# A change to a kernel

A Trainium2 kernel in raw Bass. Each change is traced through the code before it is run; then its result is given, and at the end why.

## The inputs

From the reference program:

~~~python
kernel_name = 'mk_perceiver_d1_seqx_r4_843d24'
~~~

The reference program's inputs, by name, type and shape:

~~~text
x: float32 [32, 64, 256]
ctx_768: float32 [32, 1601, 192]
L0_xattn_Wq: float32 [256, 1024]
L0_xattn_Wkv: float32 [192, 2048]
L0_xattn_Wproj: float32 [1024, 256]
L0_xattn_bproj: float32 [256]
L0_attn_W_in: float32 [1024, 256]
L0_attn_conv_w: float32 [512, 4]
L0_attn_conv_b: float32 [512]
L0_attn_W_xproj: float32 [33, 512]
L0_attn_A_log: float32 [16]
L0_attn_D_param: float32 [512]
L0_attn_W_out: float32 [256, 512]
L0_ffn_gW1: float32 [256, 256]
L0_ffn_gb1: float32 [256]
L0_ffn_gW2: float32 [8, 256]
L0_ffn_gb2: float32 [8]
L0_ffn_eW1: float32 [8, 1024, 256]
L0_ffn_eb1: float32 [8, 1024]
L0_ffn_eW2: float32 [8, 256, 1024]
L0_ffn_eb2: float32 [8, 256]
~~~

## The kernel

This version passes the check below. Parts that the changes do not touch are left out, as marked.

~~~python
from contextlib import ExitStack
import numpy as np
import concourse.bass as bass
from concourse import mybir
F32 = mybir.dt.float32
F16 = mybir.dt.float16
ALU = mybir.AluOpType
ACT = mybir.ActivationFunctionType
AX_X = mybir.AxisListType.X
P = 128
B, T, C = 32, 64, 256
J, CTX = 1601, 192
H, DK = 16, 64
# ... lines 14 to 23 left out
DI, DS, DC = 512, 16, 4
KD = DI // P
XD = 2 * DS + 1
E, DFF = 8, 1024
FT = DFF // P
NST = 4 * FT
def bank(psum, i, n=512):
    return psum[:, 512 * i:512 * i + n]
class LayerNorm:
    def __init__(self, nc, ctx, tag, X, ident, psum, xT, nhalf, xn=None, room=None):
        def sb(name, shape):
            return ctx.enter_context(nc.sbuf_tensor(f"{tag}_{name}", shape, F32))
        def sem(name):
            return ctx.enter_context(nc.semaphore(f"{tag}_{name}"))
        self.X, self.ident, self.psum, self.xT, self.nhalf = X, ident, psum, xT, nhalf
# ... lines 39 to 52 left out
    def statistics(self, dve):
        st = self.stats
# ... lines 55 to 61 left out
        dve.tensor_tensor(self.mean[:, :], st[:, :, 1], st[:, :, 4], ALU.add).then_inc(self.stats_done, 1)
        dve.tensor_tensor(self.var[:, :], st[:, :, 2], st[:, :, 5], ALU.add).then_inc(self.stats_done, 1)
# ... lines 64 to 68 left out
        dve.scalar_tensor_tensor(self.diff[:, :], self.var[:, :], 1.0 / C, self.rstd[:, :], ALU.mult,
                                 ALU.add).then_inc(self.stats_done, 1)
        dve.wait_ge(self.stats_done, NPAIR + 6)
        dve.tensor_scalar(self.var[:, :], self.diff[:, :], EPS, None, ALU.add).then_inc(self.var_done, 1)
# ... lines 73 to 75 left out
    def pair_factors(self, dve, cols, done):
        st = self.stats
# ... lines 78 to 80 left out
        dve.tensor_tensor(mean, st[:, cols, 1], st[:, cols, 4], ALU.add).then_inc(self.stats_done, 1)
        dve.tensor_tensor(var, st[:, cols, 2], st[:, cols, 5], ALU.add).then_inc(self.stats_done, 1)
# ... lines 83 to 86 left out
        dve.scalar_tensor_tensor(diff, var, 1.0 / C, rstd, ALU.mult, ALU.add).then_inc(self.stats_done, 1)
        dve.wait_ge(self.stats_done, done + 6)
        dve.tensor_scalar(var, diff, EPS, None, ALU.add).then_inc(self.var_done, 1)
# ... lines 90 to 99 left out
    def turn(self, pe, g):
        pe.wait_ge(self.normed, 2 * g + 2)
        if g >= 4:
            pe.wait_ge(self.kept, g - 3)
        for n in range(2):
            for k in range(2):
                ins = pe.transpose(bank(self.psum, 4 + g % 4)[:, (2 * n + k) * P:(2 * n + k + 1) * P],
                                   self.xn[:, (2 * g + n) % self.slots, k * P:(k + 1) * P], self.ident[:, :])
        ins.then_inc(self.turned, 1)
    def keep(self, act, g):
        act.wait_ge(self.turned, g + 1)
        act.activation(self.xT[:, :, 2 * g * P:(2 * g + 2) * P].rearrange("p k (n t) -> p k n t", n=2),
                       bank(self.psum, 4 + g % 4).rearrange("p (n k t) -> p k n t", n=2, k=2),
                       ACT.Copy).then_inc(self.kept, 1)
class GateRoom:
    def __init__(self, Q0, sem):
# ... lines 116 to 124 left out
        self.rows = full[:, 1024:].rearrange("p (n c) -> p n c", c=C)
        self.hT = full[:, 0:2048]
        self.eb2r = full[:, 1024:1024 + C]
# ... lines 128 to 130 left out
        self.cols = half[:, 4096:6144]
        self.wrow = [half[:, 6144 + 512 * h:6656 + 512 * h] for h in range(4)]
def halves_by_column(pool, nat, cols, st, room):
# ... lines 134 to 136 left out
        ins = pool.tensor_copy(v[:, h, 0], nat[:, h])
    ins.then_inc(room.hi_cut, 1)
    pool.wait_ge(room.hi_cut, st + 1)
    for h in range(4):
        ins = pool.tensor_tensor(v[:, h, 1], nat[:, h], v[:, h, 0], ALU.subtract)
# ... lines 142 to 147 left out
class StateSpaceWeights:
# ... lines 149 to 161 left out
    def load(self, nc, sp, a, n):
        if n == 0:
            sp.dma_start(self.Win, a["WinT"].rearrange("(k p) n -> p k n", p=P)).then_inc(self.loaded, 16)
        elif n == 1:
            sp.dma_start(self.Wx, a["Wx"].rearrange("(k p) n -> p k n", p=P)).then_inc(self.loaded, 16)
            sp.dma_start(self.spread, a["spread"]).then_inc(self.loaded, 16)
        elif n == 2:
# ... lines 169 to 176 left out
def build(nc, a, out):
    with ExitStack() as top:
        def sem(name):
            return top.enter_context(nc.semaphore(name))
# ... lines 181 to 185 left out
        psum = top.enter_context(nc.psum_tensor("psum", [P, 8 * 512], F32))
        X = sb("X", [P, NPAIR, C])
# ... lines 188 to 190 left out
        XS = nc.dram_tensor("x_rows", (B * T, C), F32, kind="Internal").ap()
# ... lines 192 to 198 left out
def attention(nc, a, sem, tensor_in, psum, X, ident, nhalf, xT, Q0, ss):
    with ExitStack() as ctx:
# ... lines 201 to 205 left out
        Wp16 = sb("Wp16", [P, 2, HP, C], F16)
        qT = sb("qT", [P, HP, 2, PAIR_TOK], F16)
        Q = [Q0, sb("Q1", [P, 4, 2, H * T], F16)]
# ... lines 209 to 228 left out
        bpr = sb("bpr", [P, C])
        Wk32 = Q[1][:, :, :, :].rearrange("p s b n -> p (s b n)").bitcast(F32)
        WvS = Wk32[:, 0:HP * 3 * P].rearrange("p (g s n) -> p g s n", g=HP, s=3)
        Wpr = yN[1][:, :, :].rearrange("p n c -> p (n c)")[:, 0:2 * HP * C].bitcast(F32).rearrange("p (g c) -> p g c", g=HP)
# ... lines 233 to 238 left out
        XN2 = [v.bitcast(F32)[:, 0:9 * C].rearrange("p (n c) -> p n c", c=C)
# ... lines 240 to 247 left out
        CHUNKS = [(max(0, 512 * c - SB), min(J, 512 * (c + 1) - SB)) for c in range(4)]
        psP = bank(psum, 4, C)
        psT = bank(psum, 5)
        psO = bank(psum, 6)
        psM = bank(psum, 7)
        wk_flat = WkD[:, :, :, :, :].rearrange("p w g h n -> p w (g h n)")
        CUTS = HP // 2
        def fold_bank(n):
            return bank(psum, 4 + n % 3).rearrange("p (g c) -> p g c", c=C)
# ... lines 257 to 293 left out
        def place(G):
            p, t = divmod(G, 16)
            b, tt = divmod(t, HP)
# ... lines 297 to 299 left out
        def loaded_by(K):
            return 16 * sum(transfers(k % PIECES) for k in range(K % RING, K + 1, RING))
        def half_cols(part):
            return slice(0, JH) if part % 2 == 0 else slice(JH, J)
        block = ctx.enter_context(nc.Block())
        @block.sync
        def _(sp):
            def load(K):
                be, part = divmod(K, PIECES)
# ... lines 309 to 315 left out
                elif part < 4:
# ... lines 317 to 319 left out
                elif part < 7:
                    m = 4 * (part - 4)
                    sp.dma_start(s[:, 0:4 * CTX].rearrange("p (m c) -> p m c", c=CTX), yn[:, m:m + 4, :]).then_inc(done, 16)
                else:
                    rest = a["ctxR"][be]
                    for cols in (slice(0, CTX), slice(CTX, 2 * CTX)):
# ... lines 326 to 333 left out
            for g in (0, 4):
                if g:
                    load(0)
                for h2 in range(2):
                    for half in (slice(0, DK), slice(DK, P)):
# ... lines 339 to 355 left out
            for G in range(NT + BEHIND + 1):
# ... lines 357 to 370 left out
                elif G < NT - 4:
# ... lines 372 to 377 left out
        def _(pool):
            def cut(K):
                be, part = divmod(K, PIECES)
# ... lines 381 to 388 left out
                if part < 4:
# ... lines 390 to 395 left out
                    else:
                        pool.tensor_copy(T_[:, 1, cols], v).then_inc(hi_cut, 1)
                        pool.wait_ge(hi_cut, K + 1)
                        low = slice(C1, P) if part == 2 else slice(0, C1)
# ... lines 400 to 402 left out
                elif part < 7:
# ... lines 404 to 419 left out
            factor(ln, 1, slice(0, 2))
# ... lines 421 to 423 left out
            for G in range(NT):
                p, t = divmod(G, 16)
                if t == 8:
# ... lines 427 to 429 left out
                    pool.tensor_tensor(X[:, p, :], X[:, p, :], bpr[:, :], ALU.add).then_inc(x_biased, 1)
                if G == 7:
                    factor(ln, 2, slice(2, NPAIR))
                if G == NT - 6:
                    factor(ln2, 1, slice(0, NPAIR - 1))
# ... lines 435 to 440 left out
            factor(ln2, 2, slice(NPAIR - 1, NPAIR))
        @block.tensor
        def _(pe):
            def q_half(pair, half, ps=psM):
                for g in range(4):
                    for n, (w, x, k) in enumerate([(0, 0, 0), (0, 0, 1), (0, 1, 0), (0, 1, 1), (1, 0, 0), (1, 0, 1)]):
                        ins = pe.matmul(ps[:, g * P:(g + 1) * P],
                                        Wq16[:, w, k, (4 * half + g) * P:(4 * half + g + 1) * P],
                                        xh[:, x, k, pair % 2 * PAIR_TOK:(pair % 2 + 1) * PAIR_TOK],
                                        start=(n == 0), stop=(n == 5))
                ins.then_inc(q_done, 1)
            def qk_group(g, ps=psM):
                for c in range(2):
                    for h2 in range(2):
                        for w in range(2):
                            ins = pe.matmul(ps[:, (2 * c + h2) * P:(2 * c + h2 + 1) * P],
# ... lines 457 to 459 left out
            def score(G):
# ... lines 461 to 469 left out
                for c in (0, 3, 1, 2):
                    lo, hi = CHUNKS[c]
                    rows = slice(0, C1) if c < 2 else slice(C1, P)
                    pe.matmul(psS[:, lo:hi], Q[p % 2][rows, 3, b, tt * P:(tt + 1) * P], yT[b][rows, 1, lo:hi],
                              start=True, stop=False)
                for c in range(4):
                    lo, hi = CHUNKS[c]
                    for n, (q, y) in enumerate([(0, 0), (1, 1), (0, 2), (2, 0)]):
                        ins = pe.matmul(psS[:, lo:hi], Q[p % 2][:, q, b, tt * P:(tt + 1) * P],
                                        yT[b][:, y, lo:hi], start=False, stop=(n == 3))
# ... lines 480 to 497 left out
            def values(n):
                p, half = divmod(n, 2)
                for i in range(2):
                    pe.wait_ge(o_turned[i], 8 * (16 * p + HP + 4 * half + 4))
                for j in range(4):
                    g = 4 * half + j
                    for i, (s, w, part) in enumerate([(0, 0, 0), (2, 0, 0), (0, 1, 0), (1, 0, 1), (1, 1, 1)]):
                        for h2 in range(2):
                            cols = slice(h2 * DK, h2 * DK + DK)
# ... lines 507 to 509 left out
            def project(n):
                p, half = divmod(n, 2)
# ... lines 512 to 525 left out
            def turn_next(g):
# ... lines 527 to 531 left out
                for n in range(2):
                    p = 2 * g + n
                    for k in range(2):
                        ins = pe.transpose(bank(psum, g % 4)[:, (2 * n + k) * P:(2 * n + k + 1) * P],
                                           XN2[p // 9][:, p % 9, k * P:(k + 1) * P], ident[:, :])
                ins.then_inc(ln2.turned, 1)
            def fold(n):
# ... lines 539 to 544 left out
                for j in range(2):
                    g, ps = 2 * (n % CUTS) + j, fold_bank(n)
                    if n < CUTS:
                        ins = pe.matmul(ps[:, j, :], ident[:, :], Wpr[:, g, :], start=True, stop=True)
                    else:
                        for s in range(2):
                            pe.matmul(ps[:, j, 0:P], WvS[:, g, s, :], ident[:, :], start=(s == 0), stop=(s == 1))
                        for h2 in range(2):
                            cols = slice(h2 * DK, h2 * DK + DK)
                            for rows in (slice(0, C1), slice(C1, P)):
                                ins = pe.matmul(ps[rows, j, P + h2 * DK:P + h2 * DK + DK], WvS[:, g, 2, cols], ident[:, cols],
# ... lines 556 to 560 left out
            for half in range(2):
                pe.wait_ge(wq_lo, half + 1)
                q_half(0, half, bank(psum, half))
            for g in range(4):
# ... lines 565 to 567 left out
                qk_group(g, bank(psum, (2 + g) % 4))
            for G in range(NT + BEHIND + 5):
                p, t = divmod(G, 16)
# ... lines 571 to 604 left out
                if t in steps(p) and p + 1 < NPAIR:
# ... lines 606 to 611 left out
                    elif i < 3:
# ... lines 613 to 624 left out
        def _(act):
            def q_copy(n, ps=psM):
                half = n % 2
                act.wait_ge(q_done, n + 1)
                for h2 in range(2):
                    rows = slice(DK * h2, DK * h2 + DK)
                    ins = act.activation(qT[rows, 4 * half:4 * half + 4, h2, :], ps[rows, :].rearrange("p (g t) -> p g t", g=4),
                                         ACT.Copy)
                ins.then_inc(q_hi, 1)
            def qk_high(n, ps=psM):
                p, g = divmod(n, HP)
                act.wait_ge(qk_done, n + 1)
                for c in range(2):
                    ins = act.activation(Q[p % 2][:, c, :, 2 * g * T:(2 * g + 2) * T].rearrange("p b (h t) -> p h b t", h=2),
                                         ps[:, 2 * c * P:(2 * c + 2) * P].rearrange("p (h b t) -> p h b t", h=2, b=2),
                                         ACT.Copy)
# ... lines 641 to 647 left out
            def join_halves(G):
# ... lines 649 to 655 left out
                act.activation(ph[G % 2][:, J:], prob[G % 2][:, JT * P:last], ACT.Copy).then_inc(hi_twice, 1)
                act.activation(pl[G % 2][:, J:J + 2], prob[G % 2][:, last:J], ACT.Copy).then_inc(lo_joined, 1)
            def sum_low(G):
                act.wait_ge(summed, G + 1)
                act.wait_ge(recip, G + 1)
                act.activation(Olo[:, :], psO[:, CTX:2 * CTX], ACT.Copy, scale=rden[:, G % 4:G % 4 + 1]).then_inc(olo_kept, 1)
            def o_high(G):
# ... lines 663 to 665 left out
                act.activation(Oh[G % 2][:, 0:CTX], psT[:, 0:CTX], ACT.Copy).then_inc(o_hi, 1)
            def r_high(n):
# ... lines 668 to 670 left out
                act.activation(R[n % 2][:, 0, :, :], psM.rearrange("p (g t) -> p g t", g=4), ACT.Copy).then_inc(r_hi, 1)
            def keep_next(g):
                act.wait_ge(ln2.turned, g + 1)
                act.activation(xT[:, :, 2 * g * P:(2 * g + 2) * P].rearrange("p k (n t) -> p k n t", n=2),
                               bank(psum, g % 4).rearrange("p (n k t) -> p k n t", n=2, k=2), ACT.Copy).then_inc(ln2.kept, 1)
            def normal_rows(g):
                act.wait_ge(shifted, 1)
                act.wait_ge(ln.turned, g)
                for n in range(2):
                    pair = 2 * g + n
                    act.activation(xn[:, n, :], X[:, pair, :], ACT.Identity, bias=shift[:, pair:pair + 1],
                                   scale=ln.rstd[:, pair:pair + 1]).then_inc(ln.normed, 1)
            def keep_rows(g):
                act.wait_ge(ln.turned, g + 1)
                act.activation(xh[:, 0, :, :].rearrange("p k (n t) -> p k n t", n=2),
                               psM.rearrange("p (n k t) -> p k n t", n=2, k=2), ACT.Copy).then_inc(rows_hi, 1)
            def fold_high(n):
                act.wait_ge(wvp_done, n + 1)
                act.activation(folded(0, n), fold_bank(n), ACT.Copy).then_inc(wvp_hi, 1)
            act.wait_ge(w_in, 16)
            for half in range(2):
                w = slice(512 * half, 512 * half + 512)
                act.activation(Wq16[:, 0, :, w], Wq32[:, :, w], ACT.Copy).then_inc(wq_hi, 1)
            def wk_high(half):
                w = slice(2048 * half, 2048 * half + 2048)
                act.wait_ge(wk_in[half], 64)
                act.activation(wk_flat[:, 0, w], Wk32[:, w], ACT.Copy).then_inc(wk_hi, 1)
            wk_high(0)
            keep_rows(0)
            for half in range(2):
                q_copy(half, bank(psum, half))
            for g in range(4):
                qk_high(g, bank(psum, (2 + g) % 4))
            wk_high(1)
            for G in range(NT + BEHIND + 5):
                p, t = divmod(G, 16)
# ... lines 707 to 736 left out
        def _(dve):
            def q_low(n, ps=psM):
                half = n % 2
                dve.wait_ge(q_hi, n + 1)
                for h2 in range(2):
                    rows, other = slice(DK * h2, DK * h2 + DK), slice(DK - DK * h2, P - DK * h2)
                    ins = dve.tensor_tensor(qT[other, 4 * half:4 * half + 4, h2, :], ps[rows, :].rearrange("p (g t) -> p g t", g=4),
                                            qT[rows, 4 * half:4 * half + 4, h2, :], ALU.subtract)
                ins.then_inc(q_kept, 1)
            def qk_low(n, ps=psM):
                p, g = divmod(n, HP)
                dve.wait_ge(qk_hi, n + 1)
                for c in range(2):
                    hi, lo = (Q[p % 2][:, s, :, 2 * g * T:(2 * g + 2) * T].rearrange("p b (h t) -> p h b t", h=2)
                              for s in (c, 2 + c))
                    ins = dve.tensor_tensor(lo, ps[:, 2 * c * P:(2 * c + 2) * P].rearrange("p (h b t) -> p h b t", h=2, b=2),
                                            hi, ALU.subtract)
                ins.then_inc(qk_lo, 1)
            def maximum(G):
                m = 2 * (G % 2)
                for n, (lo, hi) in enumerate([(0, JH), (JH, J)]):
                    dve.wait_ge(scored, 2 * G + n + 1)
                    dve.tensor_reduce(mx[:, m + n:m + n + 1], psS[:, lo:hi], AX_X, ALU.max).then_inc(maxed, 1)
# ... lines 760 to 770 left out
            def normalise(G):
# ... lines 772 to 774 left out
                dve.scalar_tensor_tensor(psT[:, 0:CTX], psO[:, 0:CTX], rden[:, G % 4:G % 4 + 1], Olo[:, :], ALU.mult,
                                         ALU.add).then_inc(normed, 1)
# ... lines 777 to 785 left out
            def next_stats(pair):
                dve.wait_ge(x_added, pair + 1)
                dve.bn_stats(ln2.stats[:, pair, :], X[:, pair, :]).then_inc(ln2.stats_done, 1)
            def factors(norm, cols, done):
# ... lines 790 to 793 left out
                dve.tensor_tensor(mean, st[:, cols, 1], st[:, cols, 4], ALU.add).then_inc(norm.stats_done, 1)
                dve.tensor_tensor(var, st[:, cols, 2], st[:, cols, 5], ALU.add).then_inc(norm.stats_done, 1)
# ... lines 796 to 799 left out
                dve.scalar_tensor_tensor(diff, var, 1.0 / C, rstd, ALU.mult, ALU.add).then_inc(norm.stats_done, 1)
                dve.wait_ge(norm.stats_done, done + 6)
                dve.tensor_scalar(var, diff, EPS, None, ALU.add).then_inc(norm.var_done, 1)
            def next_rows(pairs):
                for pair in pairs:
                    dve.tensor_scalar(XN2[pair // 9][:, pair % 9, :], X[:, pair, :], ln2.mean[:, pair:pair + 1],
                                      ln2.rstd[:, pair:pair + 1], ALU.subtract, ALU.mult).then_inc(ln2.normed, 1)
            def row_stats(pairs):
                for pair in pairs:
                    dve.bn_stats(ln.stats[:, pair, :], X[:, pair, :]).then_inc(ln.stats_done, 1)
            def rows_low(g):
                dve.wait_ge(rows_hi, g + 1)
                hi, lo = (xh[:, h, :, :].rearrange("p k (n t) -> p k n t", n=2) for h in range(2))
                dve.tensor_tensor(lo, psM.rearrange("p (n k t) -> p k n t", n=2, k=2), hi, ALU.subtract).then_inc(rows_kept, 1)
            def wq_low(half):
                w = slice(512 * half, 512 * half + 512)
                dve.wait_ge(wq_hi, half + 1)
                dve.tensor_tensor(Wq16[:, 1, :, w], Wq32[:, :, w], Wq16[:, 0, :, w], ALU.subtract).then_inc(wq_lo, 1)
            def row_shifts():
                dve.wait_ge(ln.rstd_done, 2)
                cols = slice(2, NPAIR)
                dve.scalar_tensor_tensor(shift[:, cols], ln.mean[:, cols], -1.0, ln.rstd[:, cols], ALU.mult,
                                         ALU.mult).then_inc(shifted, 1)
            def first_rows():
                dve.wait_ge(ln.rstd_done, 1)
                for n in range(2):
                    pair = n
                    dve.tensor_scalar(xn[:, n, :], X[:, pair, :], ln.mean[:, pair:pair + 1], ln.rstd[:, pair:pair + 1],
                                      ALU.subtract, ALU.mult).then_inc(ln.normed, 1)
            def wk_low(g):
                w = slice(512 * g, 512 * g + 512)
# ... lines 831 to 840 left out
            factors(ln, slice(0, 2), 2)
# ... lines 842 to 848 left out
            q_low(0, bank(psum, 0))
            q_low(1, bank(psum, 1))
            for g in range(4):
                qk_low(g, bank(psum, (2 + g) % 4))
            for g in range(4, HP):
                wk_low(g)
            for G in range(NT + BEHIND + 5):
                p, t = divmod(G, 16)
                if G < NT:
                    maximum(G)
                    if G == 6:
                        factors(ln, slice(2, NPAIR), NPAIR + 6)
                    if G == 8:
                        row_shifts()
                    if G == NT - 8:
                        factors(ln2, slice(0, NPAIR - 1), NPAIR - 1)
# ... lines 865 to 899 left out
                if t == 6 and p:
                    dve.wait_ge(projected, 2 * p)
                    dve.wait_ge(x_biased, p)
                    dve.tensor_tensor(X[:, p - 1, :], psP, X[:, p - 1, :], ALU.add).then_inc(x_added, 1)
                if t == 7 and 0 < p < NPAIR:
                    next_stats(p - 1)
                if G == NT + 6:
                    next_stats(NPAIR - 1)
                    factors(ln2, slice(NPAIR - 1, NPAIR), NPAIR + 6)
                    dve.wait_ge(ln2.rstd_done, 2)
                    next_rows(range(NPAIR - 1, NPAIR))
def state_space(nc, a, sem, tensor_in, psum, X, ident, nhalf, xT, XS, ss, room):
# ... lines 912 to 914 left out
    GB = P // DS
# ... lines 916 to 920 left out
    with ExitStack() as ctx:
# ... lines 922 to 937 left out
        with ExitStack() as cs:
# ... lines 939 to 967 left out
            PARTS = (slice(0, NG - 1), slice(NG - 1, NG))
            pad_set = sem("pad_set")
            psD = bank(psum, 4)[0:XR, 0:GT]
# ... lines 971 to 975 left out
            def _(sp):
                sp.dma_start(XS.rearrange("(n p) c -> p n c", p=P), X[:, :, :]).then_inc(x_stored, 16)
                by_batch = a["sel"].rearrange("(h t b) s m -> h b t s m", h=2, b=GB)
                for h in range(2):
                    for b in range(GB):
                        lo = 64 * h + 8 * b
                        sp.dma_start(sel[lo:lo + 8, :, :], by_batch[h, b]).then_inc(sel_in, 16)
# ... lines 983 to 993 left out
            def low(engine, g, tiles):
                engine.wait_ge(x_hi, g + 1)
                for k in tiles:
# ... lines 997 to 1000 left out
            def _(pe):
                def project(g, m):
# ... lines 1003 to 1007 left out
                    for k in (2, 3, 0, 1):
                        if m == 1 and g and k == 0:
                            pe.wait_ge(xd_kept, g)
                        for half in range(2):
                            ins = pe.matmul(bank(psum, 4 * m + k),
# ... lines 1013 to 1021 left out
                def spread_dbl(part):
                    gs = PARTS[part]
                    for q in (2, 0, 1):
                        for b in range(GB):
                            lo = (GB - 1 - b) * DS
                            for h in range(2):
                                ins = pe.matmul(psABC[:, q * NG * T + gs.start * T:q * NG * T + gs.stop * T],
                                                spread16[:, q, lo:lo + P], xd[:, h, gs, b, :],
# ... lines 1030 to 1053 left out
            def _(act):
                act.wait_ge(ss_in, 128)
                act.wait_ge(pad_set, 1)
                def copy_x(g):
# ... lines 1058 to 1060 left out
                    act.activation(xpad[:, :, :, DC - 1:],
                                   psum[:, 0:2048].rearrange("p (k b t) -> p k b t", k=KD, b=GB),
                                   ACT.Copy).then_inc(x_copied, 1)
                def own_tap(g):
                    if g:
                        act.wait_ge(xs_done, g)
                    for k in range(KD):
                        act.activation(xc[:, k, :], bank(psum, k), ACT.Identity, bias=cb[:, k:k + 1],
                                       scale=cw[:, k, DC - 1:DC]).then_inc(tapped, 1)
                def high(g):
# ... lines 1071 to 1073 left out
                    for k in range(KD):
                        ins = act.activation(x16(g)[:, k, :, 0, :].rearrange("p c (b t) -> p b c t", b=GB),
                                             xs[g % 2][:, k, :].rearrange("p (b c t) -> p b c t", b=GB, c=TB), ACT.Copy)
                    ins.then_inc(x_hi, 1)
                def small_high(g):
                    act.wait_ge(xd_done, g + 1)
                    act.activation(xd[:, 0, g, :, :].rearrange("p b t -> p (b t)"), psD, ACT.Copy).then_inc(xd_hi, 1)
                def scaled(g, tiles):
                    for k in tiles:
                        act.activation(xD[:, k, g * GT:(g + 1) * GT], xs[g % 2][:, k, :], ACT.Copy, scale=Dp[:, k:k + 1])
                def copy_abc(part):
                    gs = PARTS[part]
                    qs = slice(0, 2) if part else slice(0, 3)
                    act.wait_ge(abc_done, part + 1)
                    act.activation(ABC[:, qs, gs, :], psABC.rearrange("p (q g t) -> p q g t", q=3, g=NG)[:, qs, gs, :],
                                   ACT.Copy).then_inc(abc_kept, 1)
                def copy_dt():
                    gs = PARTS[1]
                    act.wait_ge(dt_spread, 1)
                    act.activation(ABC[:, 2, gs, :], psABC.rearrange("p (q g t) -> p q g t", q=3, g=NG)[:, 2, gs, :],
                                   ACT.Copy).then_inc(dt_kept, 1)
                def dt_exponential(part):
                    cols = slice(PARTS[part].start * T, PARTS[part].stop * T)
# ... lines 1097 to 1105 left out
                act.activation(spread16[:, :, :], spread[:, :, :], ACT.Copy).then_inc(spread_set, 1)
# ... lines 1107 to 1142 left out
            def _(dve):
                n = [0]
                def step(ins):
                    ins.then_inc(dt_step, 1)
                    n[0] += 1
                def last():
                    dve.wait_ge(dt_step, n[0])
                def small_low(g):
                    dve.wait_ge(xd_hi, g + 1)
                    hi, lo = (xd[:, h, g, :, :].rearrange("p b t -> p (b t)") for h in range(2))
                    dve.tensor_tensor(lo, psD, hi, ALU.subtract).then_inc(xd_kept, 1)
                def step_sizes(part):
# ... lines 1155 to 1160 left out
                    step(dve.tensor_scalar(v[0], ABC[:, 2, gs, :].rearrange("p g t -> p (g t)"), 0.0, None, ALU.min))
# ... lines 1162 to 1164 left out
                    step(dve.tensor_scalar(v[2], v[1], 2.0, None, ALU.add))
                    last()
                    step(dve.reciprocal(v[3], v[2]))
                    last()
                    step(dve.tensor_tensor(v[4], v[1], v[3], ALU.mult))
                    last()
                    step(dve.tensor_tensor(v[5], v[4], v[4], ALU.mult))
# ... lines 1172 to 1174 left out
                    step(dve.tensor_scalar(v[2], v[5], 1.0 / 9, 1.0 / 7, ALU.mult, ALU.add))
                    last()
                    step(dve.tensor_tensor(v[3], v[2], v[5], ALU.mult))
                    last()
                    step(dve.scalar_tensor_tensor(v[2], v[3], 1.0 / 5, v[5], ALU.add, ALU.mult))
# ... lines 1180 to 1182 left out
                    step(dve.scalar_tensor_tensor(v[3], v[2], 1.0 / 3, v[5], ALU.add, ALU.mult))
                    last()
                    step(dve.scalar_tensor_tensor(v[2], v[3], 1.0, v[4], ALU.add, ALU.mult))
                    last()
                    step(dve.tensor_scalar(v[3], v[2], 2.0, 0.001, ALU.mult, ALU.max))
                    last()
                    step(dve.tensor_scalar(v[0], v[3], 0.1, None, ALU.min))
# ... lines 1190 to 1192 left out
                    step(dve.tensor_scalar(v[2], v[0], eA[:, 0:1], 20.0, ALU.mult, ALU.min))
                    if part:
                        dve.wait_ge(abc_kept, 2)
                    step(dve.tensor_tensor(v[3], v[0], ABC[:, 0, gs, :].rearrange("p g t -> p (g t)"), ALU.mult))
                    last()
                    step(dve.tensor_scalar(v[4], v[2], 0.0, None, ALU.max))
                    step(dve.tensor_scalar(Bb[:, gs, :].rearrange("p g t -> p (g t)"), v[3], 10.0, -10.0, ALU.min, ALU.max))
                    assert n[0] == 16 * part + 16
                dve.wait_ge(ss_in, 128)
                for g in range(NG):
                    dve.wait_ge(x_copied, g + 1)
                    for j in range(DC - 1):
                        for k in range(KD):
# ... lines 1206 to 1210 left out
                            dve.scalar_tensor_tensor(v, xpad[:, k, :, j:j + T], cw[:, k, j:j + 1], v, ALU.mult,
                                                     ALU.add).then_inc(taps, 1)
# ... lines 1213 to 1225 left out
        Wout = sb("Wout", [P, KD, C])
# ... lines 1227 to 1234 left out
        psU = [bank(psum, g) for g in range(NG)]
        psT = bank(psum, 4)
        psY = [bank(psum, 5 + n) for n in range(2)]
        LAG = 18
        def psW(p):
            return bank(psum, 7 if p < NPAIR - NG else p - NPAIR + NG, C)
# ... lines 1241 to 1279 left out
        def _(dve):
# ... lines 1281 to 1284 left out
            def add(p):
# ... lines 1286 to 1288 left out
                dve.tensor_tensor(X[:, p, :], psW(p), X[:, p, :], ALU.add).then_inc(x2_added, 1)
            for t in range(T):
                f = t // 4
                for g in range(NG):
# ... lines 1293 to 1297 left out
                    dve.scalar_tensor_tensor(h2[g][:, :], psU[g], Bb[:, g, t:t + 1], h1[g][:, :], ALU.mult,
                                             ALU.add).then_inc(h2_done, 1)
                if t % 4 == 3 and f:
                    gate(f - 1)
                if t >= LAG and (t - LAG) % KD == KD - 1:
                    add((t - LAG) // KD)
# ... lines 1304 to 1309 left out
            ln.pair_factors(dve, slice(0, EARLY), EARLY)
            add(EARLY)
            add(EARLY + 1)
            ln.pair_rows(dve, range(0, EARLY), 1)
            for p in range(EARLY + 2, NPAIR):
                add(p)
            stats(range(EARLY, NPAIR))
            ln.pair_factors(dve, slice(EARLY, NPAIR), NPAIR + 6)
            def sum_hidden(n):
                c, m = divmod(n, 2)
                dve.wait_ge(gate_relu, n + 1)
                dve.tensor_reduce(room.sums[:, m, 16 * c:16 * c + 16], Hr[n % 4].rearrange("p (t b) -> p t b", b=B), AX_X,
                                  ALU.add).then_inc(gate_sum, 1)
# ... lines 1323 to 1326 left out
        def _(act):
            def copy_sums(f):
# ... lines 1329 to 1331 left out
                act.activation(ysb[f % 2][:, :], psY[f % 2], ACT.Copy).then_inc(ysb_kept, 1)
            for t in range(1, T):
                for g in range(NG):
                    act.wait_ge(clipped, NG * (t - 1) + g + 1)
                    act.activation(h1[g][:, :], hs[g][(t + 1) % 2][:, :], ACT.Copy,
# ... lines 1337 to 1340 left out
            def relu(n):
# ... lines 1342 to 1346 left out
                act.activation(Hr[n % 4], bank(psum, n % 2), ACT.Relu, bias=room.gb1[:, n % 2:n % 2 + 1])\
# ... lines 1348 to 1361 left out
        def _(pool):
# ... lines 1363 to 1373 left out
            def through(i, g):
# ... lines 1375 to 1378 left out
                pool.tensor_tensor(o, z, x, ALU.add).then_inc(y_ready, 1)
# ... lines 1380 to 1396 left out
            ln.pair_power(pool, slice(0, EARLY), 1)
            ln.pair_power(pool, slice(EARLY, NPAIR), 2)
# ... lines 1399 to 1402 left out
        def _(pe):
# ... lines 1404 to 1416 left out
            def sums(t):
                f, s = divmod(t, 4)
# ... lines 1419 to 1427 left out
            def output(n):
                p, k = divmod(n, KD)
# ... lines 1430 to 1454 left out
            def hidden(c):
# ... lines 1456 to 1459 left out
                for m in range(2):
                    n = 2 * c + m
                    if n >= 2:
                        pe.wait_ge(gate_relu, n - 1)
                    for k in range(2):
                        ins = pe.matmul(bank(psum, n % 2), room.gW1[:, k, m * P:(m + 1) * P], xT[:, k, c * 512:(c + 1) * 512],
                                        start=(k == 0), stop=(k == 1))
                    ins.then_inc(gate_h, 1)
            for g in range(4):
                ln.turn(pe, g)
            hidden(0)
            ln.turn(pe, 4)
            hidden(1)
            for g in range(5, 8):
                ln.turn(pe, g)
            hidden(2)
            hidden(3)
def experts(nc, a, out, sem, tensor_in, psum, X, ident, nhalf, xT, room):
    NQ = T // 4
    with ExitStack() as ctx:
        sb = tensor_in(ctx)
        W1 = [sb(f"W1_{k}", [P, T, P]) for k in range(2)]
        W2 = sb("W2", [P, T, C])
        wnat = [sb(f"wnat{n}", [P, E, P]) for n in range(2)]
        cols = [room.cols, sb("wcol", [P, 16 * P], F16)[:, :]]
        wrow1, wrow2 = sb("wrow1", [P, 16 * P], F16), sb("wrow2", [P, 8 * P], F16)
        rows = [room.wrow, [wrow1[:, 512 * h:512 * h + 512] for h in range(4)],
                [xT[:, k, B * T:].bitcast(F16) for k in range(2)] + [wrow2[:, 512 * h:512 * h + 512] for h in range(2)]]
        tiles = [[v.rearrange("p (v n) -> p v n", v=4) for v in parts] for parts in rows]
        hT = room.hT
        Gbd = [sb(f"Gbd{n}", [P, T, 2], F16) for n in range(2)]
        Gexp = sb("Gexp", [P, T, B], F16)
        eb1s = sb("eb1s", [P, DFF], F16)
        eb2s = sb("eb2s", [P, C], F16)
        own = sb("own", [P, 2])
        by_row = W1[1][:, 0, 0:32]
        first = sb("first", [P, 1])
        ghi = sb("ghi", [P, T], F16)
        glo = W1[1][:, 1, 0:T // 2].bitcast(F16)
        wnat_in = [sem(f"wnat_in{n}") for n in range(2)]
        w_small = sem("ff_w_small")
        eb_done, eb_clear = sem("eb_done"), sem("eb_clear")
        g_mm = sem("g_mm")
# ... lines 1503 to 1510 stand in the diff
                src = a["WF"][0:E, :, q * DFF + ob * P:q * DFF + ob * P + P].rearrange("e p n -> p e n")
            else:
                src = a["WF"][E + ob].rearrange("p (e n) -> p e n", e=E)[:, :, (q - 2) * P:(q - 1) * P]
            sp.dma_start(wnat[st % 2][:, :, :], src).then_inc(wnat_in[st % 2], 16)
        def split(pool, st):
            pool.wait_ge(wnat_in[st % 2], 16 * ((st + 1) // 2))
            if st >= 2:
                pool.wait_ge(room.rows_in[(st - 2) % 3], 64 * ((st - 2) // 3) + 64)
            halves_by_column(pool, wnat[st % 2][:, :, :], cols[st % 2], st, room)
        hpre_all = sb("hpre", [P, 2, 512])
        hpre = [hpre_all[:, n, :] for n in range(2)]
        eb1r, eb2r = hpre_all[:, :, :].rearrange("p n c -> p (n c)"), room.eb2r
        gW2, gb2, hs = room.gW2, room.gb2, room.sums
        g32 = W1[0][:, 0, 0:T]
        gW2w = W2[:, 2:4, 0:P]
        wide = sem("wide")
        h_done = sem("h_done")
        hpre_kept = sem("hpre_kept")
        h_turned = sem("h_turned")
        h_kept = sem("h_kept")
        u_done = sem("u_done")
        added = sem("added")
# ... lines 1533 to 1549 stand in the diff
                load_natural(sp, st)
            sp.wait_ge(eb_clear, 2)
            for q in range(3):
                sp.dma_start(eb1r[32 * q:32 * q + 16, :], a["eb1"][:, None, :].to_broadcast([E, 2, DFF])).then_inc(w_small, 16)
                sp.dma_start(eb2r[32 * q:32 * q + 16, :], a["eb2"][:, None, :].to_broadcast([E, 2, C])).then_inc(w_small, 16)
            for st in range(1, NST):
                if st >= 3:
                    for m in mixed:
                        sp.wait_ge(m, 4 * (st - 2))
                for i in range(4):
                    turn_halves(sp, cols[st % 2], rows[st % 3], st, i, room)
                if st + 2 < NST:
                    load_natural(sp, st + 2)
            to = out.rearrange("(b q j) c -> j b q c", q=NQ, j=4)
            for q in range(0, NQ, 4):
                sp.wait_ge(added, 8 * (FT - 1) + q // 2 + 2)
                for j in range(4):
                    sp.dma_start(to[j][:, q:q + 4, :], X[32 * j:32 * j + 32, q:q + 4, :]).then_inc(stored, 16)
            sp.wait_ge(stored, 16 * NQ)
        @block.gpsimd
        def _(pool):
            for m in range(2):
                pool.tensor_copy(gW2w[:, m, :].rearrange("p (q e a) -> p q e a", q=8, e=E),
                                 gW2[:, m, :][:, None, :, None].to_broadcast([P, 8, E, 2])).then_inc(wide, 1)
            for st in range(1, NST):
                split(pool, st)
        @block.tensor
        def _(pe):
            def mix(st, v):
                n = 4 * st + v
                if n == 0:
                    pe.wait_ge(g_step, 7)
                    pe.wait_ge(eb_done, 1)
                if v == 0:
                    pe.wait_ge(room.rows_in[st % 3], 64 * (st // 3) + 64)
                def step(i, pair):
# ... lines 1586 to 1624 stand in the diff
                pe.wait_ge(hpre_kept, 4 * ob + G + 1)
                for r in range(4):
                    ins = pe.transpose(apply_bank(G)[:, r * P:(r + 1) * P], hpre[G % 2][:, r * P:(r + 1) * P], ident[:, :])
                ins.then_inc(h_turned, 1)
# ... lines 1629 to 1644 stand in the diff
                for j in range(4):
                    t = 4 * q + j
                    ins = pe.matmul(ps[32 * j:32 * j + 32, :], hT[:, t * B:(t + 1) * B], W2[:, t, :],
                                    start=(ob > 0), stop=True)
                if r == 1:
                    ins.then_inc(u_done, 1)
            def keep_clock(n):
                for _ in range(2 * n):
                    pe.matmul(apply_bank(2)[:, 0:2 * P], ident[:, :].bitcast(F16)[:, 0:P], ident[:, :].bitcast(F16), start=True, stop=True)
            pe.wait_ge(wide, 2)
            for m in range(2):
                ins = pe.matmul(psum[:, 1024:1024 + T], gW2w[:, m, :], hs[:, m, :], start=(m == 0), stop=(m == 1))
            ins.then_inc(g_mm, 1)
            for half in range(2 * FT + 1):
                ob, second = divmod(half, 2)
                for k in range(8):
                    if half < 2 * FT:
                        st, v = 2 * half + k // 4, k % 4
                        mix(st, v)
# ... lines 1664 to 1673 stand in the diff
                        for q in QUADS[k]:
                            apply2(ob - 1, q)
# ... lines 1676 to 1685 stand in the diff
                    act.wait_ge(h_turned, 4 * ob + G - 1)
                act.activation(hpre[G % 2], apply_bank(G), ACT.Copy).then_inc(hpre_kept, 1)
            def keep_turned(ob, G):
                act.wait_ge(h_turned, 4 * ob + G + 1)
                act.activation(hT[:, 512 * G:512 * G + 512], apply_bank(G), ACT.Relu).then_inc(h_kept, 1)
            for half in range(2 * FT + 1):
                ob, second = divmod(half, 2)
                for k in range(8):
                    if half < 2 * FT:
# ... lines 1695 to 1701 stand in the diff
                    elif ob and k == 0:
                        keep_turned(ob - 1, 3)
# ... lines 1704 to 1718 stand in the diff
                s, r = ((eb1s, eb1r), (eb2s, eb2r))[n % 2]
                if n < 2:
                    dve.tensor_copy(s[0:96, :], r[0:96, :]).then_inc(eb_done, 1)
                else:
                    dve.wait_ge(eb_done, n)
                    dve.tensor_tensor(s[64:96, :], r[64:96, :], s[64:96, :], ALU.subtract).then_inc(eb_done, 1)
            def gate_rows(q):
                rows = slice(32 * q, 32 * q + 32)
                dve.tensor_scalar(Gexp[rows, :, :], (ghi, glo, ghi)[q][rows, :][:, :, None].to_broadcast([32, T, B]),
                                  first[rows, 0:1], None, ALU.mult).then_inc(g_rows, 1)
            dve.memset(eb1r[0:96, :], 0.0).then_inc(eb_clear, 1)
            dve.memset(eb2r[0:96, :], 0.0).then_inc(eb_clear, 1)
            dve.tensor_reduce(own[:, :], ident[:, :].rearrange("p (g a) -> p a g", a=2), AX_X, ALU.add).then_inc(g_step, 1)
            dve.tensor_reduce(by_row, ident[:, :].rearrange("p (q r) -> p r q", r=32), AX_X, ALU.add).then_inc(g_step, 1)
            dve.wait_ge(g_mm, 1)
            dve.tensor_scalar(g32, psum[:, 1024:1024 + T], 1.0 / B, gb2[:, 0:1], ALU.mult, ALU.add).then_inc(g_step, 1)
            dve.wait_ge(g_step, 3)
            dve.tensor_copy(ghi[:, :], g32).then_inc(g_step, 1)
            dve.wait_ge(g_step, 4)
            dve.tensor_tensor(glo, g32, ghi[:, :], ALU.subtract).then_inc(g_step, 1)
            dve.wait_ge(g_step, 5)
            for g, part in enumerate((ghi, glo)):
                dve.tensor_tensor(Gbd[g][:, :, :], part[:, :][:, :, None].to_broadcast([P, T, 2]),
                                  own[:, :][:, None, :].to_broadcast([P, T, 2]), ALU.mult).then_inc(g_step, 1)
            dve.tensor_reduce(first[:, :], by_row[:, 0:16].rearrange("p (e a) -> p a e", a=2)[:, 0:1, :], AX_X,
                              ALU.add).then_inc(eb_done, 1)
            dve.wait_ge(eb_done, 1)
            for half in range(2 * FT + 1):
                ob, second = divmod(half, 2)
                for k in range(8):
                    if half < 2 * FT:
                        st, v = 2 * half + k // 4, k % 4
                        keep_mixed(st, v)
                    if half == 0 and k < 3:
                        gate_rows(k)
                    if half == 0 and 3 <= k < 7:
                        bias_rows(k - 3)
                    if ob and not second:
                        for Q in range(QUADS[k].start // 2, QUADS[k].stop // 2):
                            add(ob - 1, Q)
def kernel(**inputs):
    import concourse.bacc as bacc
    from concourse.bass_utils import run_bass_kernel_spmd
# ... lines 1762 to 1782 left out
    w2 = given["ffn_eW2"].reshape(E, C, FT, P).transpose(2, 3, 0, 1)
    arrays = {
        "x": given["x"].reshape(B * T, C),
# ... lines 1786 to 1798 left out
        "WF": np.concatenate([w1.reshape(E, P, 2 * DFF), w2.reshape(FT, P, E * C)]),
# ... lines 1800 to 1803 left out
    out = nc.dram_tensor("out_0", (B * T, C), F32, kind="ExternalOutput").ap()
    build(nc, a, out)
    r = run_bass_kernel_spmd(nc, [arrays], core_ids=[0])
    return r.results[0]["out_0"].reshape(B, T, C)
~~~

## The check

Each version is built for the chip and then run in the instruction-level simulator with its race detector on. The run must end, and the outputs must be finite and agree with the reference within bounds. A version can fail by a data race, a semaphore race, a deadlock, NaN or inf, wrong values, a read of memory that it has not written, or a refusal by the build. The simulator fills memory that was never written with NaN and refuses most reads of bytes that still belong to an earlier tile. The race detector takes semaphore waits and drains, with what follows from them, as order. Queue order serves between TensorE's matmuls and transposes, except in the row-tile case below; on another engine it does not order a compute instruction's write after an earlier compute instruction's read, whatever the distance. It also counts as data races, when nothing orders them, two engines on one PSUM bank and 32-partition quadrant, reads included; two matmuls from different row tiles of one tiling mode into one bank and quadrant; and two Pool instructions in which different Q7 cores both read or both write the same 16 partitions, the cores being counted from each operand's start partition. A wait on an engine's compute instruction covers its earlier compute instructions. Most reads of SBUF or PSUM bytes last written under another tensor's name are refused, padding included.

## Change 1, to the kernel above

~~~diff
--- before.py
+++ after.py
@@ -1503,8 +1503,8 @@
         g_step = sem("g_step")
         g_rows = sem("g_rows")
         mixed = [sem(f"mixed{i}") for i in range(2)]
-        kept_even = sem("kept_even")
-        kept_odd = sem("kept_odd")
+        kept_near = sem("kept_near")
+        kept_far = sem("kept_far")
         def load_natural(sp, st):
             ob, q = divmod(st, 4)
             if q < 2:
@@ -1533,17 +1533,25 @@
         stored = sem("stored")
         QUADS = [range(2 * k, 2 * k + 2) for k in range(8)]
         block = ctx.enter_context(nc.Block())
-        def mix_psum(n):
-            return psum[:, 1024 * (n % 2):1024 * (n % 2) + 1024]
+        def slot(n, pair):
+            return (2 * n + pair) % 3
         def apply_bank(n):
-            return bank(psum, 4 + n % 4)
-        def mixed_out(st, u):
-            s, cols = st % 4, slice(16 * u, 16 * u + 16)
+            return bank(psum, 6 + n % 2)
+        UPPER, LOWER, BOTH = slice(0, 4), slice(4, 8), slice(0, 8)
+        def mixed_out(n, pair, part):
+            st, v = divmod(n, 4)
+            s, lo = st % 4, 16 * (2 * v + pair) + 2 * part.start
+            cols = slice(lo, lo + 2 * (part.stop - part.start))
             if s < 2:
                 return W1[s][:, :, cols].rearrange("p t (g a) -> p t g a", a=2)
-            return W2[:, :, (s - 2) * P + 16 * u:(s - 2) * P + 16 * u + 16].rearrange("p t (g a) -> p t g a", a=2)
-        def mixed_in(n):
-            return mix_psum(n).rearrange("p (g t a) -> p t g a", g=8, a=2)
+            return W2[:, :, (s - 2) * P + cols.start:(s - 2) * P + cols.stop].rearrange("p t (g a) -> p t g a", a=2)
+        def mixed_in(n, pair, part):
+            lo = 1024 * slot(n, pair) + P * part.start
+            return psum[:, lo:lo + P * (part.stop - part.start)].rearrange("p (g t a) -> p t g a", t=T, a=2)
+        def shared(n):
+            return n >= 8 and n // 8 % 2 == 0 and n % 2 == 1
+        def far_count(n):
+            return sum(2 if shared(m) else 1 for m in range(n))
         @block.sync
         def _(sp):
             for st in (1, 2):
@@ -1586,39 +1594,42 @@
                     h, g = divmod(i, 2)
                     for q in (2 * pair, 2 * pair + 1):
                         r = slice(32 * q, 32 * q + 32)
-                        ins = pe.matmul(bank(psum, q)[:, P * h:P * h + P], tiles[st % 3][h][r, v, :],
+                        ins = pe.matmul(bank(psum, 2 * slot(n, pair) + q % 2)[:, P * h:P * h + P], tiles[st % 3][h][r, v, :],
                                         Gbd[g][r, :, :].rearrange("p t a -> p (t a)"), start=(g == 0), stop=(g == 1))
                     if i == 7:
                         ins.then_inc(mixed[pair], 1)
-                early = 2 * (n % 2)
+                if n >= 2:
+                    pe.wait_ge(kept_far, far_count(n - 1))
+                step(0, 0)
                 if n:
-                    pe.wait_ge(kept_even, n)
-                for i in range(early):
-                    step(i, 0)
-                if n:
-                    pe.wait_ge(kept_odd, n)
+                    pe.wait_ge(kept_near, n)
                 for i in range(8):
-                    if i + early < 8:
-                        step(i + early, 0)
+                    if i + 1 < 8:
+                        step(i + 1, 0)
                     step(i, 1)
+            def bias1(ob, G):
+                if ob == G == 0:
+                    pe.wait_ge(g_rows, 3)
+                    pe.wait_ge(eb_done, 5)
+                if G >= 2:
+                    pe.wait_ge(h_kept, 4 * ob + G - 1)
+                elif ob:
+                    pe.wait_ge(added, 8 * (ob - 1) + 6 + G + 1)
+                for r in range(4):
+                    q = 4 * G + r
+                    pe.matmul(apply_bank(G)[:, r * P:(r + 1) * P], Gexp[0:96, 4 * q:4 * q + 4, :].rearrange("p t b -> p (t b)"),
+                              eb1s[0:96, ob * P:(ob + 1) * P], start=(r == 0), stop=False)
             def apply1(ob, q):
                 G, r = divmod(q, 4)
-                if ob == q == 0:
-                    pe.wait_ge(g_rows, 3)
-                    pe.wait_ge(eb_done, 5)
                 if q == 0:
-                    pe.wait_ge(kept_even, 16 * ob + 8)
-                    pe.wait_ge(kept_odd, 16 * ob + 8)
-                if r == 0 and ob:
-                    pe.wait_ge(added, 8 * (ob - 1) + 4 + G + 1)
+                    pe.wait_ge(kept_near, 16 * ob + 8)
+                    pe.wait_ge(kept_far, far_count(16 * ob + 8))
                 ps = apply_bank(G)[:, r * P:(r + 1) * P]
-                pe.matmul(ps, Gexp[0:96, 4 * q:4 * q + 4, :].rearrange("p t b -> p (t b)"), eb1s[0:96, ob * P:(ob + 1) * P],
-                          start=True, stop=False)
                 for k in range(2):
                     for j in range(4):
                         t = 4 * q + j
                         ins = pe.matmul(ps[32 * j:32 * j + 32, :], xT[:, k, t * B:(t + 1) * B], W1[k][:, t, :],
-                                        start=False, stop=(k == 1))
+                                        start=False, stop=(r == 3 and k == 1))
                 if r == 3:
                     ins.then_inc(h_done, 1)
             def turn(ob, G):
@@ -1629,16 +1640,16 @@
             def apply2(ob, q):
                 Q, r = divmod(q, 2)
                 if q == 0:
-                    pe.wait_ge(kept_even, 16 * ob + 16)
-                    pe.wait_ge(kept_odd, 16 * ob + 16)
+                    pe.wait_ge(kept_near, 16 * ob + 16)
+                    pe.wait_ge(kept_far, far_count(16 * ob + 16))
                 if q % 4 == 0:
                     pe.wait_ge(h_kept, 4 * ob + q // 4 + 1)
                 if r == 0:
-                    if Q < 4:
-                        pe.wait_ge(h_kept, 4 * ob + Q + 1)
+                    if Q < 2:
+                        pe.wait_ge(h_kept, 4 * ob + 2 + Q + 1)
                     else:
-                        pe.wait_ge(added, 8 * ob + Q - 4 + 1)
-                ps = apply_bank(4 + Q)[:, r * C:(r + 1) * C]
+                        pe.wait_ge(added, 8 * ob + Q - 2 + 1)
+                ps = apply_bank(Q)[:, r * C:(r + 1) * C]
                 if ob == 0:
                     pe.matmul(ps, Gexp[0:96, 4 * q:4 * q + 4, :].rearrange("p t b -> p (t b)"), eb2s[0:96, :],
                               start=True, stop=False)
@@ -1664,10 +1675,12 @@
                     if half == 0:
                         keep_clock(3 if k % 2 == 0 else 5)
                     if second:
+                        if k in (3, 5, 7):
+                            turn(ob, k // 2 - 1)
+                        if k in (0, 1, 4, 6):
+                            bias1(ob, (k + 1) // 2)
                         for q in QUADS[k]:
                             apply1(ob, q)
-                        if k in (2, 4, 6):
-                            turn(ob, k // 2 - 1)
                     elif ob:
                         if k == 0:
                             turn(ob - 1, 3)
@@ -1676,10 +1689,12 @@
         @block.scalar
         def _(act):
             def keep_mixed(st, v):
-                pair = v % 2
-                act.wait_ge(mixed[pair], 4 * st + v + 1)
-                act.activation(mixed_out(st, 2 * v + pair), mixed_in(pair), ACT.Copy)\
-                   .then_inc(kept_odd if pair else kept_even, 1)
+                n = 4 * st + v
+                act.wait_ge(mixed[0], n + 1)
+                act.activation(mixed_out(n, 0, BOTH), mixed_in(n, 0, BOTH), ACT.Copy).then_inc(kept_near, 1)
+                if shared(n):
+                    act.wait_ge(mixed[1], n + 1)
+                    act.activation(mixed_out(n, 1, LOWER), mixed_in(n, 1, LOWER), ACT.Copy).then_inc(kept_far, 1)
             def keep_pre(ob, G):
                 act.wait_ge(h_done, 4 * ob + G + 1)
                 if 4 * ob + G >= 2:
@@ -1695,7 +1710,7 @@
                         st, v = 2 * half + k // 4, k % 4
                         keep_mixed(st, v)
                     if second:
-                        if k in (2, 4, 6):
+                        if k in (3, 5, 7):
                             keep_turned(ob, k // 2 - 1)
                         if k % 2:
                             keep_pre(ob, k // 2)
@@ -1704,15 +1719,16 @@
         @block.vector
         def _(dve):
             def keep_mixed(st, v):
-                pair = 1 - v % 2
-                dve.wait_ge(mixed[pair], 4 * st + v + 1)
-                dve.tensor_copy(mixed_out(st, 2 * v + pair), mixed_in(pair)).then_inc(kept_odd if pair else kept_even, 1)
+                n = 4 * st + v
+                part = UPPER if shared(n) else BOTH
+                dve.wait_ge(mixed[1], n + 1)
+                dve.tensor_copy(mixed_out(n, 1, part), mixed_in(n, 1, part)).then_inc(kept_far, 1)
             def add(ob, Q):
                 dve.wait_ge(u_done, 8 * ob + Q + 1)
                 if ob:
                     dve.wait_ge(added, 8 * (ob - 1) + Q + 1)
                 x = X[:, 2 * Q:2 * Q + 2, :].rearrange("p q c -> p (q c)")
-                dve.tensor_tensor(x, apply_bank(4 + Q), x, ALU.add).then_inc(added, 1)
+                dve.tensor_tensor(x, apply_bank(Q), x, ALU.add).then_inc(added, 1)
             def bias_rows(n):
                 if n == 0:
                     dve.wait_ge(w_small, 16 * 6)
~~~

### Trace

1. Hunks, in order.
- kept_even/kept_odd become kept_near/kept_far.
- Mix output goes from four fixed banks 0..3 to three two-bank slots, `slot(n, pair) = (2n+pair) % 3`, banks 0..5. `apply_bank` shrinks from banks 4..7 to banks 6 and 7. `mixed_out`/`mixed_in` gain a part (UPPER g 0..3, LOWER g 4..7). `shared` and `far_count` are new.
- `mix` gets new waits and a head start of one step. `bias1` is split out of `apply1` with new start flags.
- `apply2` gets new bank waits. PE `turn` moves to k = 3, 5, 7, and `bias1` runs at k = 0, 1, 4, 6.
- ACT `keep_mixed` always takes pair 0, plus LOWER of pair 1 when shared. ACT `keep_turned` moves to k = 3, 5, 7.
- DVE `keep_mixed` takes pair 1, all of it or UPPER. `add` reads `apply_bank(Q)`.

2. Slot reuse. Number the uses m = 2n+pair, with slot m % 3, so use m overwrites use m-3. For pair 0 of n that is pair 1 of n-2. For pair 1 of n it is pair 0 of n-1. n=0: slots 0, 1. n=1: slots 2, 0. n=2: slots 1, 2. Pair 1 waits `kept_near, n`, which is ACT's copies 0..n-1. kept_near has ACT as its only incrementer, so this count is exact. Pair 0 waits `kept_far, far_count(n - 1)`, meant as all far copies up to n-2. The intended set is right.

3. Start-up. The gate matmul writes `psum[:, 1024:1024 + T]`, bank 2, which is slot 1. DVE reads it for g32, and `pe.wait_ge(g_step, 7)` at n=0 covers that read before mix(0) pair 1 starts bank 2. Closed.

4. glo lies in W1[1] row 1. Can ACT near(4), the first write of W1[1], overtake `gate_rows(1)`, which reads glo? mix(4) waits kept_far >= far_count(3) = 3, DVE's copy of n=2. That copy follows gate_rows(0) and gate_rows(1) on DVE, and a wait on it covers them. `gate_rows(2)` reads ghi, a separate tensor. ACT near(4) waits mixed[0] >= 5, so this closes.

5. Apply banks, second half of ob. G=0 uses bank 6 (bias at k=0, apply1 at k=0,1, keep_pre at k=1, turn and keep_turned at k=3). bias1 G=2 at k=4 waits h_kept >= 4ob+1, which is keep_turned(0). G=1 uses bank 7 (k=1..3, turn at k=5), and G=3 at k=6 waits 4ob+2. turn(3) falls in the next half at k=0. apply2 Q=0 waits h_kept 4ob+3 (bank 6, G=2) and Q=1 waits 4ob+4 (bank 7, G=3). Q>=2 waits added 8ob+Q-1, which is add Q-2, the same bank. For ob>0, bias1 G=0 waits 8(ob-1)+7 (Q=6, bank 6) and G=1 waits 8(ob-1)+8 (Q=7, bank 7). Every reuse is covered.

6. Start flags. `start=(r == 0)` clears the whole bank over all four quadrants, and the PSUM page of the Trainium skill says a matmul without the flag overwrites where the bit is clear. So r=1..3 overwrite with the bias and apply1 then accumulates. No second clear comes inside the group, because bias1 and turn of the other G use the other bank. Values hold.

7. Deadlock. ACT order at k=3 is near, keep_turned(0), keep_pre(1). PE order at k=3 is mix, turn(0) (needs hpre_kept of G=0, ACT k=1), then apply1. No cycle. The far wait of mix(n) needs ACT's LOWER of n-2, which sits before near(n-1) and needs only mixed[1] >= n-1. No cycle.

8. Who increments kept_far? `shared(n)` is true for odd n with n//8 even and n >= 8: 17, 19, 21, 23, 33 and so on. Until n=16 only DVE increments. From 17, DVE adds one per n and ACT adds one more at each shared n. Two engines on one semaphore are exact only if the increments are ordered among themselves.

9. mix(18) waits far_count(17) = 17, meant as DVE copies 0..16. ACT's LOWER of n=17 waits mixed[1] >= 18, the end of mix(17). mix(17) waited far_count(16) = 16, so only DVE 0..15. Does anything put DVE's copy of n=16 before ACT's increment for 17? Between mix(16) and the end of mix(17), PE waits kept_near, hpre_kept and h_kept (ACT), and kept_far to 16 (DVE 0..15). ACT waits mixed and h_turned, both from PE. No line waits for DVE 16. So 17 can be reached by DVE 0..16, or by DVE 0..15 plus ACT 17.

10. mix(19) waits far_count(18) = 18+1 = 19, meant as DVE 0..17 plus ACT 17. DVE's copy of n=18 waits mixed[1] >= 19, the end of mix(18). mix(18) had waited kept_near >= 18, ACT's near(17), which stands before `act.activation(mixed_out(n, 1, LOWER)...` on ACT. So DVE 0..18 also gives 19 with ACT's LOWER of 17 unfinished. Could apply2 at half 2, k=2 close this? It waits h_kept <= 4 (keep_turned(0,3), ACT k=0, before LOWER 17) and added (DVE). `add` waits u_done from PE. None includes ACT after near(17).

11. What the second ambiguity exposes: mix(19) runs `step(0, 0)` before the kept_near wait. Its slot is 38 % 3 = 2, banks 4 and 5. n=17 pair 1 is 35 % 3 = 2, and LOWER is bank 5. The matmul into bank 5 may meet ACT's read, a bank conflict. The near wait that would cover LOWER 17 (kept_near >= 19) comes only after that step.

12. The same pattern returns at mix(24) with `apply1`'s wait of far_count(24), where DVE 24 can stand in for ACT 23, and in later shared halves. Before the change each kept semaphore alternated engines, but each increment followed a wait of PE on the previous count, so that alternation was ordered. The new lag of two removes that.

13. Legality: ACT and DVE read fp32 PSUM, and their outputs go to SBUF. The part slices cover 4 g blocks, 512 columns, and match on both sides. No build fault is seen.

14. Weighing. Banks, flags, glo and wait cycles close. The riskiest change is the kept_far count shared by ACT and DVE. The wait at mix(18), then mix(19), can be met by different increments, whatever the timing in one run. At mix(19) a bank conflict on bank 5 is the consequence, with a late ACT copy. The semaphore race is met first, so a semaphore race is the forecast.

Verdict before the run: it fails with a semaphore race (chance of passing: 7 in 100).

### Result

The version failed with a semaphore race.

~~~text
SemaphoreRace: Activation (I-42820) increments semaphore 245:kept_far from 18 to 19 and is not ordered after PE (I-37192)'s wait for it >= 17, which can be met by DVE (I-43295) (incremented it to 17) and also by this update: on hardware the wait may pass after either.
~~~

## Trying a fix

Step 9 found this fault: mix(18) waits for `far_count(17)` = 17, which DVE's copy of 16 or ACT's LOWER copy of 17 can complete; the run saw DVE reach 17 and ACT raise 18 to 19. Each engine's completions need their own count.

~~~diff
--- before.py
+++ after.py
@@ -1551,5 +1551,5 @@
         def shared(n):
             return n >= 8 and n // 8 % 2 == 0 and n % 2 == 1
-        def far_count(n):
+        def near_count(n):
             return sum(2 if shared(m) else 1 for m in range(n))
         @block.sync
@@ -1600,8 +1600,9 @@
                         ins.then_inc(mixed[pair], 1)
                 if n >= 2:
-                    pe.wait_ge(kept_far, far_count(n - 1))
+                    pe.wait_ge(kept_far, n - 1)
+                    pe.wait_ge(kept_near, near_count(n - 1))
                 step(0, 0)
                 if n:
-                    pe.wait_ge(kept_near, n)
+                    pe.wait_ge(kept_near, near_count(n - 1) + 1)
                 for i in range(8):
                     if i + 1 < 8:
@@ -1623,6 +1624,6 @@
                 G, r = divmod(q, 4)
                 if q == 0:
-                    pe.wait_ge(kept_near, 16 * ob + 8)
-                    pe.wait_ge(kept_far, far_count(16 * ob + 8))
+                    pe.wait_ge(kept_near, near_count(16 * ob + 8))
+                    pe.wait_ge(kept_far, 16 * ob + 8)
                 ps = apply_bank(G)[:, r * P:(r + 1) * P]
                 for k in range(2):
@@ -1641,6 +1642,6 @@
                 Q, r = divmod(q, 2)
                 if q == 0:
-                    pe.wait_ge(kept_near, 16 * ob + 16)
-                    pe.wait_ge(kept_far, far_count(16 * ob + 16))
+                    pe.wait_ge(kept_near, near_count(16 * ob + 16))
+                    pe.wait_ge(kept_far, 16 * ob + 16)
                 if q % 4 == 0:
                     pe.wait_ge(h_kept, 4 * ob + q // 4 + 1)
@@ -1695,5 +1696,5 @@
                 if shared(n):
                     act.wait_ge(mixed[1], n + 1)
-                    act.activation(mixed_out(n, 1, LOWER), mixed_in(n, 1, LOWER), ACT.Copy).then_inc(kept_far, 1)
+                    act.activation(mixed_out(n, 1, LOWER), mixed_in(n, 1, LOWER), ACT.Copy).then_inc(kept_near, 1)
             def keep_pre(ob, G):
                 act.wait_ge(h_done, 4 * ob + G + 1)
~~~

Only DVE raises `kept_far` and only ACT raises `kept_near`, so each count names one set of copies. ACT's order is near(n-2), LOWER n-2, near(n-1), which gives `near_count(n - 1)` before `step(0, 0)` and one more before pair 1. LOWER n-2 needs only mix(n-2), so no cycle arises. The remaining risk is a second fault, in the PSUM start flags or bank reuse, that the first one hid. Chance of passing: 85 in 100.

The patched version passed the check.

The run confirms that one incrementing engine per semaphore lets the version pass; the patched version was not run on a chip. The patch cures the fault. Separate counts are one way and not a necessity, as the try had it: in the original kernel two engines shared each count safely. The added `kept_near` wait before `step(0, 0)` brings new order only where `shared(n - 2)` holds, and there the slot's reuse needs ACT's LOWER copy. It gives up neither the one-step head start nor any other part of the change. No hunk was tested alone.

## Why change 1 failed

The rule that decides: for a wait for at least a count, an increment that the wait did not count is safe if it is ordered after the wait or after the increments that the wait counted. ACT's LOWER copy was ordered after neither. The original kernel alternated engines on each semaphore too, but PE's waits on `kept_even` and `kept_odd` for n preceded each next copy.

A chip could meet the fault too (not run). Passing early, mix(18) pair 0 writes slot 36 % 3 = 0, banks 0 and 1, which DVE may still be reading for pair 1 of 16 (33 % 3 = 0). The PSUM page of the Trainium skill says such an overlap on one bank and quadrant raises an error and returns wrong data.

The trace in hindsight. The forecast was right. Step 9 decided it, and it holds. The last sentence of step 8 is too strict: increments of two engines that are all counted by a wait need no order among themselves, and an increment that the wait does not count may also be ordered after the wait.

The failing run leaves the mix(19) case of steps 10 and 11 and the `far_count(24)` case of step 12 unshown. Both recount: DVE 0..18 gives 19 without ACT 17, and 25 + 3 gives 28 without ACT 23. Step 11's bank 5 conflict was not seen in a run. In the patched version mix(19) waits `kept_near` >= `near_count(18)` = 19, ACT's near copies 0..17 and LOWER 17, before `step(0, 0)`, so it is gone there. `near_count(24)` = 28 removes step 12's case in the same way, since ACT alone raises that count.

To carry over. When more than one engine increments one semaphore, check at each wait whether an increment that the wait does not count can replace an awaited one of another engine, especially where the wait lags by more than one stage.
